# A change to a kernel

A Trainium2 kernel in raw Bass. Each change is traced through the code before it is run; then its result is given, and at the end why.

## The inputs

From the reference program:

~~~python
kernel_name = 'mk_gnn_ffn_d1_gnn_r8_071fa7'
~~~

The reference program's inputs, by name, type and shape:

~~~text
x: float32 [6250, 256]
src: int32 [100000]
dst: int32 [100000]
edge_attr_96: float32 [100000, 96]
L0_gnn_u: float32 [8, 64]
L0_gnn_W1: float32 [608, 1024]
L0_gnn_b1: float32 [1024]
L0_gnn_W2: float32 [1024, 256]
L0_gnn_b2: float32 [256]
L0_ffn_gate_w: float32 [256, 16]
L0_ffn_gate_b: float32 [16]
L0_ffn_w1: float32 [16, 256, 512]
L0_ffn_b1: float32 [16, 512]
L0_ffn_w2: float32 [16, 512, 256]
L0_ffn_b2: float32 [16, 256]
L0_ffn_gamma: float32 [256]
L0_ffn_beta: float32 [256]
~~~

## The kernel

This version passes the check below. Parts that the changes do not touch are left out, as marked.

~~~python
from contextlib import ExitStack
import concourse.bass as bass
from concourse import mybir
ALU = mybir.AluOpType
ACT = mybir.ActivationFunctionType
AX_X = mybir.AxisListType.X
F32 = mybir.dt.float32
I32 = mybir.dt.int32
U32 = mybir.dt.uint32
P = 128
FMAX = 3.4028234663852886e38
EPS = 1e-5
ROUND = 12582912.0
class Area:
    def __init__(self, mem, lo, hi):
        self.mem, self.at, self.hi = mem, lo, hi
# ... lines 17 to 51 left out
    for i in range(4 * fours, n):
        body(i, i // 4, i % 4)
def after4(i, h, q, n=1):
    return i + n, h + (q + n) // 4, (q + n) % 4
def after(i, g, b, n=1):
    return i + n, g + (b + n) // 2, (b + n) % 2
def gnn_moe_kernel(nc, x, dst, edge_attr, u, gW1, gb1, gW2, gb2, gate_w, gate_b,
                   ew1, eb1, ew2, eb2, gamma, beta, out):
    N, D = x.shape
    E, EF = edge_attr.shape
    GF = u.shape[1]
    HID = gW1.shape[1]
    NX, _, FF = ew1.shape
    NT = 125
    TILES = N // NT
    MACROS = TILES // 2
    M = 2 * NT
    DC, HC, FC = D // P, HID // P, FF // P
    T = 80
    PIECES = E // T
    CHUNKS = -(-PIECES // P)
    FULL = CHUNKS - 1
    LASTP = PIECES - FULL * P
    PAD = P - LASTP
    SLOTS = CHUNKS * P
    CUTS = [(n * T // 8, (n + 1) * T // 8) for n in range(8)]
    LEVEL = 1
    LEVELS = CHUNKS // LEVEL
    ROWE = 2 * T
    ROWS = E // ROWE
    ST = 5
    GROUPS = TILES // ST
    RING = 2 * ST
    LATE = TILES - 4 * ST
    SLOT_TILES = (2 * N - NX) // P + NX
    EW = DC * FF + FC * D
    OB = 4
    HOT = 3
    LATE_M = 7
    EARLY_M = MACROS - LATE_M
    LC, EC = 2 * LATE_M, 2 * EARLY_M
    FULLS = EARLY_M * 2 * M // P
    SURE = (EARLY_M * 2 * M - NX * (P - 1)) // P
    KINDS = FULLS + NX
    OPEN = SLOT_TILES - SURE
    HALF = NX * EC // 2
    EARLY_GROUPS, LATE_GROUPS = 2 * EC // OB, 2 * LC // OB
    SLOTS_AT = 352
    WHOLE = KINDS
    AHEAD = 12
    LOOPED = WHOLE + 2
    BATCHES = [(n, min(n + 2, EARLY_M)) for n in range(AHEAD, EARLY_M, 2)] + [(n, min(n + 2, MACROS)) for n in range(EARLY_M, MACROS, 2)]
    X1_LOADS = [(n, min(n + 2, MACROS)) for n in range(0, MACROS, 2)]
    KEYS = 8192
    PADDED = MACROS * 2 * P
    SPREAD = P - 16
    CB = 4
    DEEP = 4
    HID_U = D + 3 * EF
    REST = 3 * EF - 2 * P
    QUAD = P // REST
    H_BANKS = ((2, 3, 4, 5), (5, 2, 3, 4))
    RELUS = ((3, 0, 1, 2), (4, 5, 6, 7))
    LINKS = [(lo, min(lo + 512, SLOTS)) for lo in range(0, SLOTS, 512)]
    assert TILES * NT == N and PIECES * T == E and ROWS * ROWE == E and TILES % ST == 0 and PAD % 2 == 0 and PADDED <= KEYS
    s_sum = nc.dram_tensor("run_sum", [SLOTS * T, EF], F32).ap()
    s_max = nc.dram_tensor("run_max", [SLOTS * T, EF], F32).ap()
    carry = nc.dram_tensor("piece_carry", [SLOTS, 2 * EF], F32).ap()
    x2_d = nc.dram_tensor("x2_normed", [PADDED, D], F32).ap()
    x1_d = nc.dram_tensor("x1_rows", [PADDED, D], F32).ap()
    ya_d = nc.dram_tensor("expert_rows", [2 * KEYS + SLOT_TILES * P, D], F32).ap()
    def by_pair(t):
        return t.rearrange("(i p a) d -> i p a d", a=2, p=P)
    def batch_rows(t, m0, m1):
        return by_pair(t)[m0:m1].rearrange("i p a d -> p i a d")
    def home(i):
        return EARLY_M - 1 - i if i < EARLY_M else EARLY_M - 1 + MACROS - i
    def block_at(n):
        return n + LATE_M if n < EARLY_M else n - EARLY_M
    def node_rows_of(m):
        return x[bass.ds(m * M, 2 * P)].rearrange("(p a) d -> p a d", a=2)
    dst2 = dst.rearrange("(r c) -> r c", c=ROWE)
    dst_rows = dst.rearrange("(q t) -> q t", t=T)
    edges_q = edge_attr.rearrange("(q t) f -> q t f", t=T)
    sum_q = s_sum.rearrange("(q t) f -> q t f", t=T)
    max_q = s_max.rearrange("(q t) f -> q t f", t=T)
    with ExitStack() as ctx:
        def sem(name):
            return ctx.enter_context(nc.semaphore(name))
        TOTAL = 53200
        KEPT = 5760
        mem = ctx.enter_context(nc.sbuf_tensor("mem", [P, TOTAL], F32))
        A1 = KEPT + 3 * T * EF
        W2_AT = A1 - NX * FC * D
        k = Area(mem, 0, KEPT)
        ident = k.take(P)
        ident_beta = k.take(NT, parts=NT + 1)
        upper = k.take(NT, parts=NT)
        ones = k.take(P)
        zeros = k.take(P)
        numbers = k.take(P)
        b1col = k.take(HC)
        cbias = k.take(HC)
        b2bc = k.take(2, D, parts=NT)
        gammabc = k.take(D, parts=NT)
        betabc = k.take(D, parts=NT)
        gwt = k.take(DC, NX)
        gbbc = k.take(NX, parts=NT)
        eb1c = k.take(NX, FC)
        epsc = k.take(1)
        node = k.take(TILES, parts=NT)
        below = k.take(TILES, parts=NT)
        heads_seen, rows_seen, rowf, endn, has, cp, rch, tA, tB, tC = (k.take(TILES, parts=NT) for _ in range(10))
        startn = k.take(TILES + 2, parts=NT)
        nextn = k.take(TILES, parts=NT)
        rowbias = k.take(1, parts=NT)
# ... lines 168 to 195 left out
        W1x = a.take(DC, HID)
        W1a = a.take(2, HID)
        W1r = a.take(2, P)
        W2 = a.take(HC, D)
# ... lines 200 to 212 left out
        XT = [a.take(DC, M) for _ in range(2)]
        AT = [a.take(3, M) for _ in range(2)]
        H = a.take(HC, M)
        RES = a.take(2, D, parts=NT)
        x2T = a.take(DC, M)
# ... lines 218 to 230 left out
        b1row = a.take(P, parts=HC)
        eb1row = a.take(P, parts=NX * FC)
        urow = a.take(GF, parts=1)
        u0 = a.take(1, parts=GF)
        W1u = a.take(HID, parts=GF)
        a = Area(mem, WORK_END, TOTAL)
        OL = [a.take(OB, P, parts=NT) for _ in range(HOT)]
        OH = [a.take(OB, KINDS, parts=NT) for _ in range(HOT)]
        a = Area(mem, WORK_END, TOTAL)
        w1now = [a.take(DC, FF) for _ in range(4)]
        a = Area(mem, KEPT, W2_AT)
        XG = [a.take(D) for _ in range(2)]
        v0 = a.take(2, TILES, parts=NT)
        ioe, cA, cL, totp, nf, Ii, Ie, n128, e128, jump, rho, n2, I2, I2F, B2 = (a.take(NX, parts=NT) for _ in range(15))
        extra = a.take(1, parts=NT)
        V1 = a.take(KINDS)
        VT = a.take(P, parts=KINDS)
        Sel = a.take(OPEN, parts=KINDS)
        firstI, firstP, second_by = (a.take(NX, parts=NT) for _ in range(3))
        tbase, tau = (a.take(1, parts=KINDS) for _ in range(2))
        at = a.at
        Oa, Ob, Rk = (a.take(EC, NX, parts=NT) for _ in range(3))
        both, cum, keepm, rank = (a.take(NX, EC, parts=NT) for _ in range(4))
        hiq, loq = (a.take(2, EC, parts=NT) for _ in range(2))
        tcmp = a.take(SURE, NX, parts=1)
        tsum = a.take(SURE, parts=1)
        a = Area(mem, at, W2_AT)
        OaL, ObL, RkL = (a.take(LC, NX, parts=NT) for _ in range(3))
        bothL, cumL, keepL, rankL = (a.take(NX, LC, parts=NT) for _ in range(4))
        hiqL, loqL = (a.take(2, LC, parts=NT) for _ in range(2))
        tcmpL = a.take(OPEN, NX, parts=1)
        tsumL, tsumF = (a.take(OPEN, parts=1) for _ in range(2))
        OLL = [a.take(OB, P, parts=NT) for _ in range(HOT)]
        OHL = [a.take(OB, OPEN, parts=NT) for _ in range(HOT)]
        a = Area(mem, W_AT, WORK)
        eb2bc = a.take(NX, D)
        a.take(2, P)
        XgT = [a.take(DC, P) for _ in range(2)]
        hT = [a.take(FC, P) for _ in range(2)]
        YO = [a.take(D) for _ in range(2)]
        a = Area(mem, WORK, WORK_END)
        FX1all = a.take(2 * MACROS, D)
        a = Area(mem, KEPT + 2 * D, W2_AT)
        FYnear = [[a.take(CB, D) for _ in range(2)] for _ in range(2)]
        WN = [a.take(2, D, parts=NT) for _ in range(2)]
        WY = [[FYnear[n // 2][n % 2][:, 2 * kk:2 * kk + 2] for kk in range(2)] for n in range(DEEP)]
        a = Area(mem, W2_AT, A1)
        FY = FYnear + [[a.take(CB, D) for _ in range(2)] for _ in range(2)]
        FN, FO = ([a.take(CB, D, parts=NT) for _ in range(2)] for _ in range(2))
        def x1_rows(m0, m1, parts=NT):
            return FX1all[0:parts, 2 * m0:2 * m1]
        ps = ctx.enter_context(nc.psum_tensor("ps", [P, 8 * 512], F32))
        def bank(n, lo=0, hi=512, parts=P):
            return ps[0:parts, n * 512 + lo:n * 512 + hi]
        keep = [bank(7, b * 2 * T, (b * 2 + 1) * T) for b in range(2)]
        bound = [bank(7, (b * 2 + 1) * T, (b * 2 + 2) * T) for b in range(2)]
        WS = [ps[0:NT, (4 + b) * 512:(5 + b) * 512].rearrange("p (a d) -> p a d", a=2) for b in range(2)]
        FS, FZ = ([ps[0:NT, (at + 2 * b) * 512:(at + 2 * b + 2) * 512].rearrange("p (a d) -> p a d", a=CB) for b in range(2)] for at in (0, 4))
        ld_dst, ld_par, consts, consts_step = sem("ld_dst"), sem("ld_par"), sem("consts_ready"), sem("consts_step")
        mask_step, dve_setup = sem("mask_step"), sem("dve_setup")
        diag_ready, heads_spread, heads_copied, link_step = sem("diag_ready"), sem("heads_spread"), sem("heads_copied"), sem("link_step")
        below_ready, heads_counted, row_step, rows_ready = sem("below_ready"), sem("heads_counted"), sem("row_step"), sem("rows_ready")
        row_got = [sem(f"row_got{i}") for i in range(RING)]
        row_counted = sem("row_counted")
        starts_ready, ends_got, index_ready = sem("starts_ready"), sem("ends_got"), sem("index_ready")
        u_psum, u_ready, eb1_psum, eb1_ready = sem("u_psum"), sem("u_ready"), sem("eb1_psum"), sem("eb1_ready")
        cbias_psum, cbias_ready = sem("cbias_psum"), sem("cbias_ready")
        moments1_step, norm1_step, rstd1_ready = sem("moments1_step"), sem("norm1_step"), sem("norm1_rstd_ready")
        ld_w = sem("ld_w")
        e_got = [sem(f"edges_got{i}") for i in range(2)]
        sum_scanned, max_scanned, carry_step, carry_ready = sem("sum_scanned"), sem("max_scanned"), sem("carry_step"), sem("carry_ready")
        st_sum = sem("sum_stored")
        st_max = [sem(f"max_stored{i}") for i in range(2)]
        st_car = [sem(f"carry_stored{i}") for i in range(2)]
        chunk_done = sem("chunk_in_dram")
        gathered = [sem(f"gathered{i}") for i in range(2)]
        diffed, picked = sem("diffed"), sem("picked")
        pick_step = sem("pick_step")
        ix_copied, carried, joined, node_rows = sem("ix_copied"), sem("carried"), sem("joined"), sem("node_rows")
        xr_got = [sem(f"xr_got{i}") for i in range(2)]
        residual_ready, x1_ready = sem("residual_ready"), sem("x1_ready")
        moments2_step, norm2_step, rstd2_ready = sem("moments2_step"), sem("norm2_step"), sem("norm2_rstd_ready")
        turned, turned_out = sem("turned"), sem("turned_out")
        h_psum, h_ready, g_psum, g_out = sem("h_psum"), sem("h_ready"), sem("g_psum"), sem("g_out")
        x1_st, x2_st = sem("x1_rows_stored"), sem("x2_rows_stored")
        x2_rows, x2_stored, x2_turned, x2_out, logits, logits_out, eb2_loaded = sem("x2_rows"), sem("x2_stored"), sem("x2_turned"), sem("x2_turned_out"), sem("logits"), sem("logits_out"), sem("eb2_loaded")
        prefix_in, prefix_out, gap_ready, e_gap, sel_ready = sem("prefix_in"), sem("prefix_out"), sem("gap_ready"), sem("e_gap"), sem("moved_tiles_ready")
        ol_ready, oh_ready, hot_used = sem("lo_hot_ready"), sem("hi_hot_ready"), sem("one_hots_used")
        slots_ready, texp_ready, w_loaded = sem("slots_ready"), sem("tile_experts_ready"), sem("expert_weights_loaded")
        slot_copied, into_copied = sem("slot_copied"), sem("into_copied")
        xg_got = [sem(f"slot_rows_got{i}") for i in range(2)]
        xt_psum, xt_ready, h1_psum = sem("xt_psum"), sem("xt_ready"), sem("h1_psum")
        w1_got = [sem(f"w1_got{i}") for i in range(4)]
        h2_ready, y_psum, y_ready = sem("h2_ready"), sem("y_psum"), sem("y_ready")
        yo_stored = [sem(f"expert_rows_stored{i}") for i in range(2)]
        fx_got = sem("final_x1_got")
        fy_got = [sem(f"final_y_got{i}") for i in range(DEEP)]
        f_x2, f_second, f_step, f_read, f_var, f_sd, f_stat, f_norm, f_scaled, f_z, f_out = (sem(f"final_{n}") for n in ("x2", "second", "step", "y_read", "var", "sd", "stat", "norm", "scaled", "residual", "out"))
        wy_got = [sem(f"ahead_y_got{i}") for i in range(DEEP)]
        w_x2, w_step, w_read, w_var, w_sd, w_stat, w_norm, w_scaled, w_out, w_stored = (sem(f"ahead_{n}") for n in ("x2", "step", "y_read", "var", "sd", "stat", "norm", "scaled", "out", "stored"))
        pad_rows, beta_row = sem("pad_rows"), sem("beta_in_pad_row")
        pads_zeroed = sem("pads_zeroed")
        out_stored = [sem(f"out_stored{i}") for i in range(2)]
        passed = sem("waits_passed")
        def hold(eng, sem, value):
            eng.wait_ge(sem, value)
            eng.sem_inc(passed, 1)
# ... lines 338 to 341 left out
            shape.insert(axis, n)
            return ap.unsqueeze(axis).to_broadcast(shape)
        block = ctx.enter_context(nc.Block())
        @block.sync
        def _(sp):
            sp.dma_start(Dst[:, 1:CHUNKS, :], dst_rows[LASTP:PIECES, :].rearrange("(s p) t -> p s t", p=P)).then_inc(ld_dst, 16)
            sp.dma_start(Dst[PAD:P, 0, :], dst_rows[0:LASTP, :]).then_inc(ld_dst, 16)
            sp.dma_start(Dst[0:PAD, 0, :], dst_rows[0:PAD, :]).then_inc(ld_dst, 16)
            def load_edges(b, lo, first=0):
                for t0, t1 in CUTS:
                    sp.dma_start(Eb[b][first:P, t0:t1, :], edges_q[bass.ds(lo, P - first), t0:t1, :]).then_inc(e_got[b], 16)
            load_edges(0, PIECES - P)
            load_edges(1, PIECES - 2 * P)
            def weight(dst_ap, src):
                sp.dma_start(dst_ap, src).then_inc(ld_w, 16)
            weight(W1x, gW1[0:D, :].rearrange("(c p) h -> p c h", p=P))
            weight(W1a, gW1[D:D + 2 * P, :].rearrange("(s f) h -> f s h", f=P))
            for n in range(QUAD):
                weight(W1r[REST * n:REST * (n + 1)], gW1[D + 2 * P:HID_U, :].rearrange("r (q n h) -> n r q h", n=QUAD, h=P)[n])
            weight(W2, gW2.rearrange("(c p) d -> p c d", p=P))
            weight(b2bc, spread(row(gb2, NT), 1, 2))
            sp.wait_ge(pad_rows, 1)
            sp.dma_start(GOp[NT:NT + 1], spread(row(beta, 1), 1, 2)).then_inc(beta_row, 16)
            weight(gwt, gate_w.rearrange("(c p) e -> p c e", p=P))
            weight(gbbc, row(gate_b, NT))
            weight(gammabc, row(gamma, NT))
            weight(betabc, row(beta, NT))
            def edge_chunk(s, g, b):
                sp.wait_ge(sum_scanned, s + 1)
                for t0, t1 in CUTS:
                    sp.dma_start(sum_q[bass.ds(s * P, P), t0:t1, :], Sb[:, t0:t1, :]).then_inc(st_sum, 16)
                sp.wait_ge(max_scanned, s + 1)
                for t0, t1 in CUTS:
                    sp.dma_start(max_q[bass.ds(s * P, P), t0:t1, :], Eb[b][:, t0:t1, :]).then_inc(st_max[b], 16)
                sp.wait_ge(carry_ready, s + 1)
                sp.dma_start(carry[bass.ds(s * P, P)], CR[b].rearrange("p s f -> p (s f)")).then_inc(st_car[b], 16)
                if isinstance(s, int) and s < 2:
                    lo, hi = ((LATE, TILES), (0, LATE))[s]
                    sp.wait_ge(starts_ready, s + 1)
                    sp.dma_start(nextn[0:NT - 1, lo:hi], startn[1:NT, lo:hi]).then_inc(ends_got, 16)
                    sp.dma_start(nextn[NT - 1:NT, lo:hi], startn[0:1, lo + 2:hi + 2]).then_inc(ends_got, 16)
                sp.wait_ge(st_sum, (s + 2) * 16 * len(CUTS))
                sp.wait_ge(st_max[b], (g + 1) * 16 * len(CUTS))
                sp.wait_ge(st_car[b], (g + 1) * 16)
                sp.sem_inc(chunk_done, 1)
                if isinstance(s, int) and s + 2 == FULL:
                    load_edges(b, 0, PAD)
                elif not isinstance(s, int) or s + 2 < FULL:
                    load_edges(b, PIECES - 3 * P - s * P)
            edge_chunk(0, 0, 0)
            edge_chunk(1, 0, 1)
            in_pairs(sp, CHUNKS, edge_chunk, ahead=4, first=2)
            for e in range(NX):
                sp.dma_start(w2all[:, e], ew2[e].rearrange("(c p) d -> p c d", p=P)).then_inc(w_loaded, 16)
            for kk in range(2):
                unused = ya_d[kk * KEYS:kk * KEYS + PADDED].rearrange("(i r) d -> i (r d)", r=2 * P)[:, M * D:2 * P * D]
                sp.dma_start(unused.rearrange("i (n c) -> i n c", c=P), spread(zeros[0:MACROS], 1, (2 * P - M) * D // P)).then_inc(pads_zeroed, 16)
            def first_weights(i, h, q):
                if not isinstance(i, int) or i >= 4:
                    hold(sp, h1_psum, i - 3)
                e = sp.value_load(texp[0:1, bass.ds(i, 1)], min_val=0, max_val=NX - 1)
                sp.dma_start(w1now[q], ew1[bass.ds(e, 1)].rearrange("e (c p) f -> p (e c) f", p=P)).then_inc(w1_got[q], 16)
            def load_x1(n):
                m0, m1 = X1_LOADS[n]
                sp.dma_start(x1_rows(m0, m1, P).rearrange("p (i a) d -> p i a d", a=2), batch_rows(x1_d, m0, m1)).then_inc(fx_got, 16)
            sp.wait_ge(texp_ready, 1)
            sp.wait_ge(hot_used, HOT + EARLY_GROUPS)
            for i in range(4):
                first_weights(i, 0, i)
            sp.wait_ge(h_psum, MACROS * HC)
            sp.dma_start(eb2bc, eb2.rearrange("(o e) d -> o e d", o=1).to_broadcast([P, NX, D])).then_inc(eb2_loaded, 16)
            for i in range(4, 28):
                first_weights(i, i // 4, i % 4)
                if i == 8:
                    sp.wait_ge(logits_out, MACROS + 1)
                    sp.wait_ge(x1_st, (MACROS + 1) * 16)
                    sp.wait_ge(x2_st, (MACROS + 1) * 16)
                if 8 <= i < 8 + len(X1_LOADS):
                    load_x1(i - 8)
            in_fours(sp, 52, first_weights, first=28)
            sp.wait_ge(texp_ready, 2)
            in_fours(sp, WHOLE + 6, first_weights, first=52)
            def load_ahead(n):
                if n >= DEEP:
                    sp.wait_ge(w_read, n - DEEP + 1)
                for kk in range(2):
                    sp.dma_start(WY[n % DEEP][kk].rearrange("p (i a) d -> p i a d", a=2),
                                 batch_rows(ya_d[kk * KEYS:kk * KEYS + PADDED], n, n + 1)).then_inc(wy_got[n % DEEP], 16)
            def store_rows(m0, m1, tile, sm):
                rows = out[block_at(m0) * M:(block_at(m0) + m1 - m0) * M].rearrange("(i p a) d -> p i a d", a=2, p=NT)
                done = tile.rearrange("p (i a) d -> p i a d", a=2)
                sp.dma_start(rows[0:SPREAD], done[0:SPREAD]).then_inc(sm, 16)
                sp.dma_start(rows[SPREAD:NT], done[SPREAD:NT]).then_inc(sm, 16)
            def store_ahead(n):
                sp.wait_ge(w_out, n + 1)
                store_rows(n, n + 1, x1_rows(n, n + 1), w_stored)
            def load_y(n):
                m0, m1 = BATCHES[n]
                for kk in range(2):
                    sp.dma_start(FY[n % DEEP][kk][:, 0:2 * (m1 - m0)].rearrange("p (i a) d -> p i a d", a=2),
                                 batch_rows(ya_d[kk * KEYS:kk * KEYS + PADDED], m0, m1)).then_inc(fy_got[n % DEEP], 16)
            sp.wait_ge(yo_stored[0], (WHOLE - WHOLE // 2) * 16)
            sp.wait_ge(yo_stored[1], WHOLE // 2 * 16)
            sp.wait_ge(pads_zeroed, 32)
            for n in range(DEEP):
                load_ahead(n)
            for i in range(WHOLE + 6, SLOT_TILES):
# ... lines 449 to 479 left out
        def _(pool):
# ... lines 481 to 492 left out
            st.mark(pool.iota(node, pattern=[[M, MACROS], [1, 2]], base=0, channel_multiplier=2,
# ... lines 494 to 507 left out
            for n in range(GROUPS):
                lo, hi = TILES - (n + 1) * ST, TILES - n * ST
                pool.wait_ge(rows_ready, n + 1)
                for j in range(lo, hi):
                    slot = n * ST + j - lo
# ... lines 513 to 675 left out
        def _(act):
# ... lines 677 to 682 left out
            for b in range(2):
                rows = NT if b == 0 else P
                act.dma_start(XR[b][0:rows], x[N - M * (b + 1):N - M * (b + 1) + 2 * rows].rearrange("(p a) d -> p a d", a=2)).then_inc(xr_got[b], 16)
            for sm in (x1_st, x2_st):
                act.sem_inc(sm, 16)
            def count_heads(n):
                for j in range(TILES - (n + 1) * ST, TILES - n * ST):
# ... lines 690 to 692 left out
                    act.activation(junk[at % 2], ps[0:NT, PAD:SLOTS:2], ACT.Sign, bias=below[:, j:j + 1], scale=-1.0,
                                   accum_out=heads_seen[:, j:j + 1]).then_inc(heads_counted, 1)
            def count_row(n):
                for j in range(TILES - (n + 1) * ST, TILES - n * ST):
# ... lines 697 to 700 left out
                    act.activation(rowjunk[at % 2], SR[:, at % RING, :], ACT.Sign, bias=below[:, j:j + 1], scale=-1.0,
                                   accum_out=rows_seen[:, j:j + 1]).then_inc(row_counted, 1)
            def pick_rows(n):
                lo, hi = TILES - (n + 1) * ST, TILES - n * ST
                act.wait_ge(heads_counted, (n + 1) * ST)
                act.activation(rowf[:, lo:hi], heads_seen[:, lo:hi], ACT.Relu, bias=rowbias, scale=0.5).then_inc(row_step, 1)
                act.wait_ge(row_step, n + 1)
                act.activation(rowU[:, lo:hi], rowf[:, lo:hi], ACT.Identity).then_inc(rows_ready, 1)
# ... lines 709 to 716 left out
            act.activation(u0, bank(4, HC, HC + 1, GF), ACT.Identity).then_inc(u_ready, 1)
# ... lines 718 to 721 left out
            act.activation(cbias, bank(4, 0, HC), ACT.Identity).then_inc(cbias_ready, 1)
            act.wait_ge(eb1_psum, 1)
            act.activation(eb1c.rearrange("p e c -> p (e c)"), bank(3, 0, NX * FC), ACT.Identity).then_inc(eb1_ready, 1)
            for n in range(3, GROUPS):
                count_heads(n)
                pick_rows(n)
                count_row(n - 2)
            for n in range(GROUPS - 2, GROUPS):
                count_row(n)
            def carry_in(i, g, b):
                act.wait_ge(gathered[b], (g + 1) * 6 * 16)
                for a in range(2):
                    act.activation(CS[b][:, a, :], GC[b][:, a, 0:EF], ACT.Identity, scale=cp[:, bass.ds(2 * (MACROS - 1 - i) + a, 1)])
                hold(act, diffed, i + 1)
                for a in range(2):
                    act.activation(take_p[:, a, :], diff[:, a, :], ACT.Sign, scale=cp[:, bass.ds(2 * (MACROS - 1 - i) + a, 1)]).then_inc(pick_step, 1)
                act.wait_ge(pick_step, 3 * i + 2)
                act.activation(take_c, take_p, ACT.Relu).then_inc(pick_step, 1)
                act.wait_ge(pick_step, 3 * i + 3)
                act.activation(take_p, take_c, ACT.Identity, bias=ones[0:NT, 0:1], scale=-1.0).then_inc(carried, 1)
            def moments1(i, g, b, part):
                s2 = Steps(act, moments1_step, i * 4)
                if part == 0:
                    act.wait_ge(xr_got[b], (g + 1) * 16)
                    if not isinstance(i, int) or i:
                        act.wait_ge(rstd1_ready, i)
                    for a in range(2):
                        s2.mark(act.activation(dropped2, XR[b][0:NT, a, :], ACT.Identity, scale=-1.0 / D, accum_out=mean1[:, a:a + 1]))
                        s2.wait()
                else:
                    s2.n = 2
                    for a in range(2):
                        s2.mark(act.activation(dropped2, XR[b][0:NT, a, :], ACT.Square, bias=mean1[:, a:a + 1], accum_out=dev_1[:, a:a + 1]))
                        s2.wait()
            def load_x(i, b):
                act.dma_start(XR[b], node_rows_of(MACROS - 1 - i)).then_inc(xr_got[b], 16)
            def mask_rows(i, g, b):
                act.wait_ge(joined, i + 2)
                for a in range(2):
                    j = bass.ds(2 * (MACROS - 1 - i) + a, 1)
                    act.activation(NB[b][:, a, 0:2 * EF], RAW[b][:, a, :, :].rearrange("p s f -> p (s f)"), ACT.Identity, scale=has[:, j])
                    act.activation(NB[b][:, a, 2 * EF:2 * P], RAW[b][:, a, 0, 0:EF - REST], ACT.Identity, scale=rch[:, j])
                    act.activation(NB[b][:, a, 2 * P:3 * P].rearrange("p (n r) -> p n r", n=QUAD), spread(RAW[b][:, a, 0, EF - REST:EF], 1, QUAD),
                                   ACT.Identity, scale=rch[:, j])
                act.wait_ge(rstd1_ready, i + 1)
                for a in range(2):
                    ins = act.activation(XN[b][:, a, :], XR[b][0:NT, a, :], ACT.Identity, bias=nmr_1[:, a:a + 1], scale=rstd_1[:, a:a + 1])
                ins.then_inc(node_rows, 1)
            def take_turned(i, g, b):
                act.wait_ge(turned, i + 3)
                act.activation(XT[b], bank(0, 0, DC * M).rearrange("p (c n) -> p c n", c=DC), ACT.Identity)
                act.activation(AT[b][:, 0:2, :], bank(1, 0, 2 * M).rearrange("p (s n) -> p s n", s=2), ACT.Identity)
                act.activation(AT[b][:, 2, :], bank(6, 0, M), ACT.Identity).then_inc(turned_out, 1)
            def relu(i, q):
                act.wait_ge(h_psum, i * HC + (q + 1) * QUAD)
                if q == 0:
                    act.wait_ge(g_psum, i + 1)
                for hc in RELUS[q]:
                    act.activation(H[:, hc, :], bank(H_BANKS[q][hc - q * QUAD], 0, M), ACT.Relu, bias=cbias[:, hc:hc + 1]).then_inc(h_ready, 1)
            def moments2(i, part):
                s2 = Steps(act, moments2_step, i * 4)
                if part == 0:
                    act.wait_ge(x1_ready, i + 1)
                    if not isinstance(i, int) or i:
                        act.wait_ge(rstd2_ready, i)
                    for a in range(2):
                        s2.mark(act.activation(dropped2, GO[:, a, :], ACT.Identity, scale=-1.0 / D, accum_out=mean2[:, a:a + 1]))
                        s2.wait()
                else:
                    s2.n = 2
                    for a in range(2):
                        s2.mark(act.activation(dropped2, GO[:, a, :], ACT.Square, bias=mean2[:, a:a + 1], accum_out=dev_2[:, a:a + 1]))
                        s2.wait()
            def write_x2(i):
                act.wait_ge(rstd2_ready, i + 1)
                act.wait_ge(x2_turned, i + 1)
                hold(act, x2_st, (i + 1) * 16)
                for a in range(2):
                    ins = act.activation(X2now[:, a, :], GO[:, a, :], ACT.Identity, bias=nmr_2[:, bass.ds(2 * (MACROS - 1 - i) + a, 1)],
                                         scale=rstd_2[:, bass.ds(2 * (MACROS - 1 - i) + a, 1)])
                ins.then_inc(x2_rows, 1)
            def store_x1(i, to):
                act.wait_ge(x1_ready, i + 1)
                if isinstance(i, int) and i == 0:
                    act.wait_ge(beta_row, 16)
                act.dma_start(by_pair(x1_d)[bass.ds(to, 1)], GOp).then_inc(x1_st, 16)
            def store_x2(i, to):
                act.wait_ge(x2_rows, i + 1)
                act.dma_start(by_pair(x2_d)[bass.ds(to, 1)], X2p).then_inc(x2_st, 16)
            def take_x2(r, at=6):
                act.wait_ge(x2_turned, r + 2)
                act.wait_ge(logits, r + 1)
                act.activation(x2T, bank(at, 0, DC * M).rearrange("p (c n) -> p c n", c=DC), ACT.Identity).then_inc(x2_out, 1)
            def take_logits(r, at=6):
                act.wait_ge(logits, r + 2)
                act.activation(Lo[:, bass.ds(2 * (MACROS - 1 - r), 2), :], bank(at, 0, 2 * NX, NT).rearrange("p (a e) -> p a e", a=2),
                               ACT.Identity).then_inc(logits_out, 1)
            def take_g(i, g, b):
                act.wait_ge(g_psum, i + 2)
                act.wait_ge(x1_st, (i + 1) * 16)
                for a in range(2):
                    ins = act.activation(GO[:, a, :], bank(5, a * D, (a + 1) * D, NT), ACT.Identity)
                ins.then_inc(g_out, 1)
            def gnn_step(i, g, b, to=None):
                more = not isinstance(i, int) or i + 1 < MACROS
                norm = not isinstance(i, int) or i >= 1
                to = home(i - 1) if isinstance(i, int) else to
                logit = not isinstance(i, int) or i >= 2
                if norm:
                    store_x1(i - 1, to)
                if more:
                    moments1(*after(i, g, b), 0)
                    moments1(*after(i, g, b), 1)
# ... lines 835 to 866 left out
            def expert_relu(i, g, b):
# ... lines 868 to 870 left out
                for c in range(FC):
                    ins = act.activation(hT[b][:, c, :], bank(2 + b, c * P, (c + 1) * P), ACT.Relu,
                                         bias=eb1c[:, bass.ds(e, 1), c])
# ... lines 874 to 894 left out
            def ahead_normed(n):
# ... lines 896 to 899 left out
                for a in range(2):
                    j = 2 * block_at(n) + a
                    ins = act.activation(WS[n % 2][:, a, :], FX1all[0:NT, 2 * n + a, :], ACT.Identity, bias=nmr_2[:, j:j + 1], scale=rstd_2[:, j:j + 1])
                ins.then_inc(w_x2, 1)
            def ahead_deviation(n):
                act.wait_ge(w_var, n + 1)
                act.activation(sdc[n % 2][:, 0:2], mvc[n % 2][:, 0:2, 1], ACT.Sqrt, bias=epsc[0:NT]).then_inc(w_sd, 1)
            def ahead_norm(n):
# ... lines 908 to 910 left out
                for a in range(2):
                    ins = act.activation(WN[n % 2][:, a, :], WS[n % 2][:, a, :], ACT.Identity, bias=nmc[n % 2][:, a:a + 1], scale=rsc[n % 2][:, a:a + 1])
                ins.then_inc(w_norm, 1)
            for i in range(LOOPED, SLOT_TILES):
# ... lines 915 to 918 left out
                elif at >= 5 and at % 2:
                    ahead_deviation((at - 5) // 2)
                elif at >= 6:
# ... lines 922 to 927 left out
            def normed_again(n):
# ... lines 929 to 931 left out
                for a in range(2 * (m1 - m0)):
                    j = 2 * block_at(m0) + a
                    ins = act.activation(FS[n % 2][:, a, :], FX1all[0:NT, 2 * m0 + a, :], ACT.Identity, bias=nmr_2[:, j:j + 1], scale=rstd_2[:, j:j + 1])
                ins.then_inc(f_x2, 1)
            def deviation(n):
                tiles = 2 * (BATCHES[n][1] - BATCHES[n][0])
                act.wait_ge(f_var, n + 1)
                act.activation(sdc[n % 2][:, 0:tiles], mvc[n % 2][:, 0:tiles, 1], ACT.Sqrt, bias=epsc[0:NT]).then_inc(f_sd, 1)
            def last_norm(n):
                m0, m1 = BATCHES[n]
                act.wait_ge(f_stat, n + 1)
                if n >= 2:
                    act.wait_ge(f_out, n - 1)
                for a in range(2 * (m1 - m0)):
                    ins = act.activation(FN[n % 2][:, a, :], FS[n % 2][:, a, :], ACT.Identity, bias=nmc[n % 2][:, a:a + 1], scale=rsc[n % 2][:, a:a + 1])
                ins.then_inc(f_norm, 1)
            act.wait_ge(y_ready, SLOT_TILES + 2)
            normed_again(0)
            normed_again(1)
            for n in range(len(BATCHES)):
                deviation(n)
                last_norm(n)
                if n + 2 < len(BATCHES):
                    normed_again(n + 2)
        @block.tensor
        def _(pe):
            for sm, n in ((turned, 2), (turned_out, 1), (h_ready, HC), (g_psum, 1), (g_out, 1), (logits, 1), (x2_out, 1), (logits_out, 1),
                          (hot_used, HOT), (x2_turned, 1), (xt_psum, 2), (xt_ready, 2), (h2_ready, 2), (y_psum, 2), (y_ready, 2)):
                pe.sem_inc(sm, n)
            pe.wait_ge(consts, 1)
            pe.wait_ge(diag_ready, 1)
            for lo, hi in LINKS:
                ins = pe.matmul(ps[0:NT, lo:hi], ones[:, 0:NT], diag[:, lo:hi], start=True, stop=True)
            ins.then_inc(heads_spread, 1)
            pe.wait_ge(ld_par, 4 * 16)
            pe.matmul(bank(4, HC, HC + 1, GF), urow, ones[0:1, 0:1], start=True, stop=True).then_inc(u_psum, 1)
            pe.transpose(bank(3, 0, NX * FC), eb1row, ident[0:NX * FC, 0:NX * FC]).then_inc(eb1_psum, 1)
            pe.wait_ge(u_ready, 1)
            pe.matmul(bank(4, 0, HC), b1row, ident[0:HC, 0:HC], start=True, stop=False)
            for hc in range(HC):
                ins = pe.matmul(bank(4, hc, hc + 1), W1u[:, hc * P:(hc + 1) * P], u0, start=False, stop=(hc == HC - 1))
            ins.then_inc(cbias_psum, 1)
            pe.wait_ge(eb1_ready, 1)
            pe.wait_ge(cbias_ready, 1)
            pe.wait_ge(ld_w, (8 + QUAD) * 16)
            def turn(i, g, b):
                pe.wait_ge(node_rows, i + 1)
                pe.wait_ge(turned_out, i + 1)
                if not isinstance(i, int) or i >= 3:
                    pe.wait_ge(logits_out, i - 1)
                for a in range(2):
                    for c in range(DC):
                        pe.transpose(bank(0, c * M + a * NT, c * M + (a + 1) * NT), XN[b][:, a, c * P:(c + 1) * P], ident[0:NT, 0:NT])
                    for s in range(3):
                        at = bank(1, s * M, (s + 1) * M) if s < 2 else bank(6, 0, M)
                        ins = pe.transpose(at[:, a * NT:(a + 1) * NT], NB[b][:, a, s * P:(s + 1) * P], ident[0:NT, 0:NT])
                ins.then_inc(turned, 1)
            def layer1(i, g, b, between=None):
                pe.wait_ge(turned_out, i + 2)
                for q in range(HC // QUAD):
                    for n in range(QUAD):
                        hc = q * QUAD + n
                        h = bank(H_BANKS[q][n], 0, M)
                        if q:
                            pe.wait_ge(h_ready, (i + 1) * HC + n + 1)
                        elif n < QUAD - 1:
                            pe.wait_ge(h_ready, i * HC + QUAD + n + 2)
                        else:
                            pe.wait_ge(g_out, i + 1)
                        for c in range(DC):
                            pe.matmul(h, W1x[:, c, hc * P:(hc + 1) * P], XT[b][:, c, :], start=(c == 0), stop=False)
                        for s in range(2):
                            pe.matmul(h, W1a[:, s, hc * P:(hc + 1) * P], AT[b][:, s, :], start=False, stop=False)
                    for n in range(QUAD):
                        pe.matmul(bank(H_BANKS[q][n], 0, M), W1r[REST * n:REST * (n + 1), q, :], AT[b][REST * n:REST * (n + 1), 2, :],
                                  start=False, stop=True).then_inc(h_psum, 1)
                    if between and q == 0:
                        between()
            def layer2(i, g, b, between=None):
                for a in range(2):
                    for hc in range(HC):
                        if a == 0 and (hc == 0 or hc > QUAD):
                            pe.wait_ge(h_ready, (i + 1) * HC + max(hc, QUAD) + 1)
                        ins = pe.matmul(bank(5, a * D, (a + 1) * D, NT), H[:, hc, a * NT:(a + 1) * NT], W2[:, hc, :], start=(hc == 0), stop=(hc == HC - 1))
                    if between and a == 0:
                        between()
                ins.then_inc(g_psum, 1)
            def turn_x2(r, at=6):
                pe.wait_ge(x2_rows, r + 1)
                pe.wait_ge(logits_out, r + 1)
                if not isinstance(r, int) or r + 2 < MACROS:
                    pe.wait_ge(turned_out, r + 4)
                for a in range(2):
                    for c in range(DC):
                        ins = pe.transpose(bank(at, c * M + a * NT, c * M + (a + 1) * NT), X2now[:, a, c * P:(c + 1) * P], ident[0:NT, 0:NT])
                ins.then_inc(x2_turned, 1)
            def router(r, at=6):
                pe.wait_ge(x2_out, r + 2)
                for a in range(2):
                    for c in range(DC):
                        ins = pe.matmul(bank(at, a * NX, (a + 1) * NX, NT), x2T[:, c, a * NT:(a + 1) * NT], gwt[:, c, :],
                                        start=(c == 0), stop=(c == DC - 1))
                ins.then_inc(logits, 1)
            def early_counts(half):
                pe.wait_ge(prefix_in, half + 1)
                c = slice(half * HALF, (half + 1) * HALF)
                pe.matmul(bank(7, 0, HALF, NT), upper, both.rearrange("p e j -> p (e j)")[:, c], start=True, stop=False)
                ins = pe.matmul(bank(7, 0, HALF, NT), ones[0:NT, 0:NT], cum.rearrange("p e j -> p (e j)")[:, c], start=False, stop=True)
                if half == 0:
                    ins = pe.matmul(bank(7, HALF, HALF + NX, NT), ones[0:NT, 0:NT], totp, start=True, stop=True)
                ins.then_inc(prefix_out, 1)
            def early_slots(lo, hi):
                for n in range(lo, hi):
                    pe.wait_ge(oh_ready, n + 1)
                    for m in range(OB):
                        ins = pe.matmul(bank(7, SLOTS_AT, SLOTS_AT + KINDS), OL[n % HOT][:, m, :], OH[n % HOT][:, m, :],
                                        start=(n == 0 and m == 0), stop=(n == EARLY_GROUPS - 1 and m == OB - 1))
                    ins.then_inc(hot_used, 1)
            def gnn_step(i, g, b, amid1=None, behind1=None, amid2=None):
                def between1():
                    if not isinstance(i, int) or i >= 2:
                        router(i - 2)
                    if amid1:
                        amid1()
                def between2():
                    if not isinstance(i, int) or i >= 1:
                        turn_x2(i - 1)
                    if amid2:
                        amid2()
                layer1(i, g, b, between1)
                if behind1:
                    behind1()
                if not isinstance(i, int) or i + 1 < MACROS:
                    turn(*after(i, g, b))
                layer2(i, g, b, between2)
            turn(0, 0, 0)
# ... lines 1068 to 1129 left out
            for i in range(28):
# ... lines 1131 to 1133 left out
                elif i == 2:
                    router(MACROS - 1, 5)
                elif i == 11:
                    late_counts()
                elif i == 18:
                    moved_slots()
                elif 19 <= i < 19 + LATE_GROUPS:
# ... lines 1141 to 1159 left out
        def _(dve):
# ... lines 1161 to 1233 left out
            def index(lo, hi, part):
                c = slice(lo, hi)
                m = slice(lo // 2, hi // 2)
# ... lines 1237 to 1239 left out
                op(dve.tensor_copy(endn[:, lo:hi:2], startn[:, lo + 1:hi:2]))
# ... lines 1241 to 1245 left out
                op(dve.tensor_scalar(gatei[:, m], tC[0:1, lo:hi:2], -1.0, float(CHUNKS), ALU.mult, ALU.add))
# ... lines 1247 to 1253 left out
                op(dve.tensor_copy(endn[:, lo + 1:hi:2], nextn[:, lo:hi:2]))
# ... lines 1255 to 1292 left out
            def places(Os, rank_, R, lo, hi):
                for kk, O in enumerate(Os):
                    op(dve.tensor_tensor(R, O, rank_.rearrange("p e j -> p j e"), ALU.mult))
                    op(dve.tensor_reduce(lo[:, kk, :], R, AX_X, ALU.add))
                op(dve.tensor_scalar(hi, lo, 1.0 / P, -0.5 + 0.5 / P, ALU.mult, ALU.add))
                op(dve.tensor_scalar(hi, hi, ROUND, None, ALU.add))
                op(dve.tensor_scalar(hi, hi, ROUND, None, ALU.subtract))
                op(dve.scalar_tensor_tensor(out=flat(lo), in0=flat(hi), scalar=-float(P), in1=flat(lo), op0=ALU.mult, op1=ALU.add))
            def hot_rows(n, per, c0, kinds, low, high, lo, hi):
                for m in range(OB):
                    kk, j = divmod(n * OB + m, per)
                    st.mark(dve.tensor_scalar(low[n % HOT][:, m, :], numbers[0:NT], lo[:, kk, j:j + 1], None, ALU.is_equal))
# ... lines 1305 to 1308 left out
            def slot_tables(psum, lo, hi):
                c = slice(lo, hi)
# ... lines 1311 to 1313 left out
                op(dve.tensor_scalar(fromU[:, c], second[:, c], float(PADDED - 2 * P + M - 1), None, ALU.min))
# ... lines 1315 to 1405 left out
            def late_experts(part):
# ... lines 1407 to 1410 left out
                elif part == 1:
# ... lines 1412 to 1450 left out
            for i in range(30):
# ... lines 1452 to 1454 left out
                elif i == 6:
                    late_second()
                elif i == 7:
                    late_columns()
                elif i == 12:
                    late_bases()
                    late_ranks()
                elif i == 13:
                    places((OaL, ObL), rankL, RkL, loqL, hiqL)
                elif i == 14:
                    late_moves()
                elif i == 15:
                    late_experts(0)
                elif i == 16:
                    late_experts(1)
                elif i == 28:
                    late_experts(2)
                elif 17 <= i < 17 + LATE_GROUPS:
                    late_hot(i - 17)
                elif i == 26:
                    choice_weights()
                elif i == 27:
# ... lines 1477 to 1509 left out
            for i in range(LOOPED, SLOT_TILES):
# ... lines 1511 to 1517 left out
                elif at >= 3:
# ... lines 1519 to 1604 left out
~~~

## The check

Each version is built for the chip and then run in the instruction-level simulator with its race detector on. The run must end, and the outputs must be finite and agree with the reference within bounds. A version can fail by a data race, a semaphore race, a deadlock, NaN or inf, wrong values, a read of memory that it has not written, or a refusal by the build. The simulator fills memory that was never written with NaN and refuses most reads of bytes that still belong to an earlier tile.

## Change 1, to the kernel above

~~~diff
--- before.py
+++ after.py
@@ -110,8 +110,8 @@
     HID_U = D + 3 * EF
     REST = 3 * EF - 2 * P
     QUAD = P // REST
-    H_BANKS = ((2, 3, 4, 5), (5, 2, 3, 4))
-    RELUS = ((3, 0, 1, 2), (4, 5, 6, 7))
+    H_BANKS = ((2, 2, 3, 3), (5, 5, 4, 4))
+    EVEN_BANK = 256
     LINKS = [(lo, min(lo + 512, SLOTS)) for lo in range(0, SLOTS, 512)]
     assert TILES * NT == N and PIECES * T == E and ROWS * ROWE == E and TILES % ST == 0 and PAD % 2 == 0 and PADDED <= KEYS
     s_sum = nc.dram_tensor("run_sum", [SLOTS * T, EF], F32).ap()
@@ -282,6 +282,9 @@
         ps = ctx.enter_context(nc.psum_tensor("ps", [P, 8 * 512], F32))
         def bank(n, lo=0, hi=512, parts=P):
             return ps[0:parts, n * 512 + lo:n * 512 + hi]
+        def h_at(q, n):
+            lo = n % 2 * EVEN_BANK
+            return bank(H_BANKS[q][n], lo, lo + M)
         keep = [bank(7, b * 2 * T, (b * 2 + 1) * T) for b in range(2)]
         bound = [bank(7, (b * 2 + 1) * T, (b * 2 + 2) * T) for b in range(2)]
         WS = [ps[0:NT, (4 + b) * 512:(5 + b) * 512].rearrange("p (a d) -> p a d", a=2) for b in range(2)]
@@ -776,8 +779,9 @@
                 act.wait_ge(h_psum, i * HC + (q + 1) * QUAD)
                 if q == 0:
                     act.wait_ge(g_psum, i + 1)
-                for hc in RELUS[q]:
-                    act.activation(H[:, hc, :], bank(H_BANKS[q][hc - q * QUAD], 0, M), ACT.Relu, bias=cbias[:, hc:hc + 1]).then_inc(h_ready, 1)
+                for n in range(QUAD):
+                    hc = q * QUAD + n
+                    act.activation(H[:, hc, :], h_at(q, n), ACT.Relu, bias=cbias[:, hc:hc + 1]).then_inc(h_ready, 1)
             def moments2(i, part):
                 s2 = Steps(act, moments2_step, i * 4)
                 if part == 0:
@@ -991,27 +995,23 @@
                 for q in range(HC // QUAD):
                     for n in range(QUAD):
                         hc = q * QUAD + n
-                        h = bank(H_BANKS[q][n], 0, M)
-                        if q:
-                            pe.wait_ge(h_ready, (i + 1) * HC + n + 1)
-                        elif n < QUAD - 1:
-                            pe.wait_ge(h_ready, i * HC + QUAD + n + 2)
-                        else:
+                        h = h_at(q, n)
+                        if q and n == 0:
                             pe.wait_ge(g_out, i + 1)
                         for c in range(DC):
-                            pe.matmul(h, W1x[:, c, hc * P:(hc + 1) * P], XT[b][:, c, :], start=(c == 0), stop=False)
+                            pe.matmul(h, W1x[:, c, hc * P:(hc + 1) * P], XT[b][:, c, :], start=(c == 0 and n % 2 == 0), stop=False)
                         for s in range(2):
                             pe.matmul(h, W1a[:, s, hc * P:(hc + 1) * P], AT[b][:, s, :], start=False, stop=False)
                     for n in range(QUAD):
-                        pe.matmul(bank(H_BANKS[q][n], 0, M), W1r[REST * n:REST * (n + 1), q, :], AT[b][REST * n:REST * (n + 1), 2, :],
+                        pe.matmul(h_at(q, n), W1r[REST * n:REST * (n + 1), q, :], AT[b][REST * n:REST * (n + 1), 2, :],
                                   start=False, stop=True).then_inc(h_psum, 1)
                     if between and q == 0:
                         between()
             def layer2(i, g, b, between=None):
                 for a in range(2):
                     for hc in range(HC):
-                        if a == 0 and (hc == 0 or hc > QUAD):
-                            pe.wait_ge(h_ready, (i + 1) * HC + max(hc, QUAD) + 1)
+                        if a == 0 and (hc == 0 or hc > QUAD + 1):
+                            pe.wait_ge(h_ready, (i + 1) * HC + max(hc, QUAD + 1) + 1)
                         ins = pe.matmul(bank(5, a * D, (a + 1) * D, NT), H[:, hc, a * NT:(a + 1) * NT], W2[:, hc, :], start=(hc == 0), stop=(hc == HC - 1))
                     if between and a == 0:
                         between()
~~~

### Trace

1. The hunks, in order.
- Hunk 1: `H_BANKS` becomes `((2, 2, 3, 3), (5, 5, 4, 4))`, `RELUS` goes, and `EVEN_BANK = 256` is new.
- Hunk 2: `h_at(q, n)` gives columns 0 to M, or 256 to 256+M, of a bank.
- Hunk 3: `relu` reads `h_at` in plain order and increments `h_ready` per strip.
- Hunk 4: in `layer1` the `h_ready` waits go and the `g_out` wait moves from q=0, n=3 to q=1, n=0. `start` is true only for even n. The W1r matmuls write `h_at`.
- Hunk 4 too: the first wait of `layer2` rises from QUAD+1 to QUAD+2 strips.

2. Shapes. NT = 125 gives M = 250. `RELUS` named strips 0 to 7 in two fours, so HC = 8 and QUAD = 4. QUAD = P // REST with the pieces `W1r[REST * n:REST * (n + 1)]` gives REST = 32. `bank(5, a * D, (a + 1) * D)` for two a fits one bank at D = 256, so DC = 2. The strips occupy columns 0..249 and 256..505 of 512. They do not overlap and neither crosses a bank. `RELUS` had its one printed use in `relu`, which no longer names it.

3. Is the second strip of a bank accumulated properly? For q=0, n=0 the c=0 matmul has start true and writes 128 partitions, so it clears the written bits of all of bank 2. Its remaining three matmuls add. Then n=1 writes columns 256..505 with `start=(c == 0 and n % 2 == 0)` false. The Trainium skill's PSUM page says a matmul without the first flag overwrites where the bit is clear and adds where it is set. The c=0 matmul of n=1 therefore overwrites, and c=1 and the two W1a matmuls add. No later start in bank 2 comes before the W1r matmuls. Strip 0 keeps its bits, so the sums are right on this count. Bank 3 (n=2, 3) and banks 5 and 4 in q=1 follow the same pattern. Stale bits from an earlier trip are cleared by the even strip's start.

4. Do q=0 writes to banks 2 and 3 wait for the previous readers? `h_ready` starts at 8 through `pe.sem_inc(sm, n)`.
- Trip i=0: no relu has read yet. `eb1_ready` and `cbias_ready` were awaited for the setup use of banks 3 and 4, and `pe.wait_ge(turned_out, i + 2)` stands in front.
- Trip i=1: `layer2(0)` waited for 8+6 = 14, then 15 at hc=6 and 16 at hc=7. All eight relus of trip 0 were complete before `layer1(1)` in the PE queue.
- Trip i=10: `layer2(9)` waited for 86, 87 and 88, which is 8 plus 80. The last trip behaves alike.
The removed `h_ready` waits for banks 2, 3 and 4 are thus covered by `layer2`.

5. Is bank 5 safe? q=1, n=0 waits `g_out >= i + 1`. With the initial 1, this means `take_g(i-1)` is complete; it increments on its second activation. Then strips 4 and 5 are written and read by relus 4 and 5. `layer2(i)` writes bank 5 after `h_ready >= (i + 1) * 8 + 6`, which is relus 0 to 5 of trip i in issue order. The raised threshold covers both readers. Relus 6 and 7 may still read bank 4 while PE writes bank 5, which is a different bank.

6. Is H itself ready? `layer2` at hc=0..5 rests on count 6. hc=6 waits for 7 and hc=7 for 8, and the relus now run 0, 1, 2, 3, 4, 5, 6, 7. Each strip is complete when read. H is overwritten only after `g_psum >= i + 1`, which is still in `relu`.

7. Could the waits form a cycle? In the old order `layer1` needed `take_g(i-1)` before it finished q=0, so ACT already had `take_g(i-1)` ahead of `relu(i, 0)`. The new wait comes later and asks for the same increment. `relu(i, 1)` needs only the eight `h_psum` increments, none of which now needs an `h_ready` of trip i. No cycle appears. The ACT body of `gnn_step` is partly left out, but this order follows from the printed waits of the old version.

8. Do ACT reads meet PE writes in one bank? `relu(i, 0)` waits for `h_psum >= i*8 + 4`, so all four strips of banks 2 and 3 are complete before it reads either. Meanwhile PE writes banks 5 and 4 for q=1, or bank 6 in `router`. `relu(i, 1)` waits for all eight, then reads 5 and 4 while PE does `turn` in banks 0, 1 and 6. Engine against engine is clean.

9. Do PE writes meet PE writes? The second loop of `layer1` issues, with nothing between,
`pe.matmul(h_at(q, n), W1r[REST * n:REST * (n + 1), q, :], AT[b][REST * n:REST * (n + 1), 2, :], ...)`.
Operands start at partitions 0, 32, 64 and 96 with 32 rows each, so the four matmuls are four row tiles. The skill's TensorE page says matmuls on distinct row groups run concurrently, starting about 4 ns apart. Formerly their outputs were banks 2, 3, 4 and 5, one per row tile. Now n=0 (rows 0..31) and n=1 (rows 32..63) both write bank 2, all four quadrants, 250 columns each. n=2 and n=3 both write bank 3.

10. Does something separate them? Each carries `.then_inc(h_psum, 1)` but PE waits for none of these. PE queue order is the only order. The PSUM page states that different row tiles may not access the same bank at the same time, that software must synchronise them, and that two such writes into one bank × quadrant raise a collision from 4 columns up. Different columns do not help, because the collision is per bank and quadrant. In-order completion does not help either, since the two streams overlap in time. This is a fault on trip 0, q=0, n=1, and it recurs for n=3 and in banks 5 and 4.

11. Does the same hold where a full-height matmul precedes a W1r matmul? No: the full-height matmuls write banks 2 and 3 as well, but they and the 32-row matmuls are not of one tiling mode, and the PSUM page's collision is between different row tiles of one tiling mode.

12. Weighing. The written bits, reuse of banks 2 to 5, H and the wait counts all close. Against it stands the pair of W1r row tiles in one bank with no wait between them, a PSUM bank conflict met in the first `layer1`. The doubt is whether the checker reports concurrency inside one engine. The forecast is a race report on the PSUM bank.

Verdict before the run: it fails with a data race (chance of passing: 27 in 100).

### Result

The version failed with a data race.

~~~text
PsumBankConflict: PSUM bank conflict (core 0): PE WRITE(ps) and the earlier PE WRITE(ps) both use PSUM bank 2, partitions 0-31, and nothing orders them: the earlier instruction is PE instruction #41 and engine PE is only synchronized with PE instructions through #24. PSUM collision: two Tensor Engine matmuls from different row tiles (stationary operands at SBUF partitions 0 and 32, tiling mode 32x128) write the same PSUM bank quadrant (partitions 0-127 and 0-127) without ordering. The PE array runs different row tiles of one tiling mode concurrently; on trn2 this is NRT error 1004 (PSUM_COLLISION) at 4 or more fp32 columns per matmul and silently wrong sums at 1-2 columns.
Prior Instruction I-8006 :  PE Matmult out=[dt.float32@ps_set+1024:[[4096, 128], [1, 250]]] in=[dt.float32@mem_set+44580:[[53200, 32], [1, 250]], dt.float32@mem_set+32896:[[53200, 32], [1, 128]]] start_tensor_calc=False stop_tensor_calc=True tile_size=(32, 128) tile_position=(0, 0)  update:S[h_psum]++1
Current Instruction I-8007 :  PE Matmult out=[dt.float32@ps_set+1280:[[4096, 128], [1, 250]]] in=[dt.float32@mem_set+1746980:[[53200, 32], [1, 250]], dt.float32@mem_set+1735296:[[53200, 32], [1, 128]]] start_tensor_calc=False stop_tensor_calc=True tile_size=(32, 128) tile_position=(32, 0)  update:S[h_psum]++1
~~~

## Why change 1 failed

Another version passed the same check. Against the failing version (the hunks that bear on the fault; 3 others are left out):

~~~diff
--- before.py
+++ after.py
@@ -110,8 +111,8 @@
     HID_U = D + 3 * EF
     REST = 3 * EF - 2 * P
     QUAD = P // REST
-    H_BANKS = ((2, 2, 3, 3), (5, 5, 4, 4))
-    EVEN_BANK = 256
+    H_BANKS = ((2, 3, 4, 5), (5, 2, 3, 4))
+    RELUS = ((3, 0, 1, 2), (4, 5, 6, 7))
     LINKS = [(lo, min(lo + 512, SLOTS)) for lo in range(0, SLOTS, 512)]
     assert TILES * NT == N and PIECES * T == E and ROWS * ROWE == E and TILES % ST == 0 and PAD % 2 == 0 and PADDED <= KEYS
     s_sum = nc.dram_tensor("run_sum", [SLOTS * T, EF], F32).ap()
@@ -282,9 +283,6 @@
         ps = ctx.enter_context(nc.psum_tensor("ps", [P, 8 * 512], F32))
         def bank(n, lo=0, hi=512, parts=P):
             return ps[0:parts, n * 512 + lo:n * 512 + hi]
-        def h_at(q, n):
-            lo = n % 2 * EVEN_BANK
-            return bank(H_BANKS[q][n], lo, lo + M)
         keep = [bank(7, b * 2 * T, (b * 2 + 1) * T) for b in range(2)]
         bound = [bank(7, (b * 2 + 1) * T, (b * 2 + 2) * T) for b in range(2)]
         WS = [ps[0:NT, (4 + b) * 512:(5 + b) * 512].rearrange("p (a d) -> p a d", a=2) for b in range(2)]
@@ -995,23 +993,27 @@
                 for q in range(HC // QUAD):
                     for n in range(QUAD):
                         hc = q * QUAD + n
-                        h = h_at(q, n)
-                        if q and n == 0:
+                        h = bank(H_BANKS[q][n], 0, M)
+                        if q:
+                            pe.wait_ge(h_ready, (i + 1) * HC + n + 1)
+                        elif n < QUAD - 1:
+                            pe.wait_ge(h_ready, i * HC + QUAD + n + 2)
+                        else:
                             pe.wait_ge(g_out, i + 1)
                         for c in range(DC):
-                            pe.matmul(h, W1x[:, c, hc * P:(hc + 1) * P], XT[b][:, c, :], start=(c == 0 and n % 2 == 0), stop=False)
+                            pe.matmul(h, W1x[:, c, hc * P:(hc + 1) * P], XT[b][:, c, :], start=(c == 0), stop=False)
                         for s in range(2):
                             pe.matmul(h, W1a[:, s, hc * P:(hc + 1) * P], AT[b][:, s, :], start=False, stop=False)
                     for n in range(QUAD):
-                        pe.matmul(h_at(q, n), W1r[REST * n:REST * (n + 1), q, :], AT[b][REST * n:REST * (n + 1), 2, :],
+                        pe.matmul(bank(H_BANKS[q][n], 0, M), W1r[REST * n:REST * (n + 1), q, :], AT[b][REST * n:REST * (n + 1), 2, :],
                                   start=False, stop=True).then_inc(h_psum, 1)
                     if between and q == 0:
                         between()
             def layer2(i, g, b, between=None):
                 for a in range(2):
                     for hc in range(HC):
-                        if a == 0 and (hc == 0 or hc > QUAD + 1):
-                            pe.wait_ge(h_ready, (i + 1) * HC + max(hc, QUAD + 1) + 1)
+                        if a == 0 and (hc == 0 or hc > QUAD):
+                            pe.wait_ge(h_ready, (i + 1) * HC + max(hc, QUAD) + 1)
                         ins = pe.matmul(bank(5, a * D, (a + 1) * D, NT), H[:, hc, a * NT:(a + 1) * NT], W2[:, hc, :], start=(hc == 0), stop=(hc == HC - 1))
                     if between and a == 0:
                         between()
~~~

`H_BANKS = ((2, 2, 3, 3), (5, 5, 4, 4))` with `h_at` puts strips 0 and 1 in one bank. The W1r loop issues its four matmuls back to back, with operands `W1r[REST * n:REST * (n + 1), q, :]` at partitions 0, 32, 64 and 96, so each is its own row tile. I-8006 (tile_position (0, 0)) writes offset 1024, which is bank 2 column 0. I-8007 (tile_position (32, 0)) writes offset 1280, which is bank 2 column 256. Both cover all 128 partitions and 250 columns. Each increments `h_psum`, but PE waits for nothing between them.

The deciding rule comes from the message and the Trainium skill's PSUM and TensorE pages: different row tiles of one tiling mode run concurrently and must not write one bank × quadrant unsynchronised. Disjoint columns do not help.

The repair restores `H_BANKS = ((2, 3, 4, 5), (5, 2, 3, 4))` and writes `bank(H_BANKS[q][n], 0, M)`, one bank per row tile, as in the first passing kernel. The returned `h_ready` and `g_out` waits serve reuse of those banks. This cures the fault.

A chip would be expected to report this collision: the page measured error 1004 at four or more columns per matmul. This kernel on a chip is not run.

The trace in hindsight. The forecast was right. Steps 9 and 10 decided it, naming n=0 and n=1 in bank 2 with only queue order between them. The counts recompute: 14, 15 and 16 for `layer2(0)`, then 86, 87 and 88 for `layer2(9)`; 32 rows per tile and 250 columns match the message. The result settles step 12's doubt: the checker does report concurrency inside PE. The 27 left for passing was too generous, given the rule step 10 cites. Step 7 rested partly on the left-out ACT body of `gnn_step`; the absence of a deadlock there, and the sums of step 3, are not run past this failure.

To carry over. When PSUM outputs are packed two to a bank, check whether the matmuls writing them have stationary operands at different start partitions in one tiling mode; such row tiles, where their outputs share a quadrant, need separate banks, or a wait or an explicit drain between them, even at disjoint columns.
